# A change to a kernel

A Trainium2 kernel in raw Bass. Each change is traced through the code before it is run; then its result is given, and at the end why.

## The inputs

From the reference program:

~~~python
kernel_name = 'mk_gnn_resnorm_d1_gnn_r8_0c3a28'
_drawn_inputs = setup_inputs
def setup_inputs(seed: int=0):
    np.random.seed(seed)
    _w = jnp.asarray
    def _rec_inputs():
        import jax
        import jax.numpy as jnp
        _gk = jax.random.key(seed)
        x = -0.000202 + 1 * jax.random.normal(jax.random.fold_in(_gk, 1), (12500, 128), jnp.float32)
        src = jax.random.randint(jax.random.fold_in(_gk, 2), (200000,), 0, 12500, jnp.int32)
        dst = jnp.minimum((12500 * jax.random.uniform(jax.random.fold_in(_gk, 3), (200000,)) ** 2.0).astype(jnp.int32), 99999)
        _o = jnp.argsort(dst, stable=True)
        src = src[_o]
        dst = dst[_o]
        edge_attr_128 = 7.68618e-05 + 1.00005 * jax.random.normal(jax.random.fold_in(_gk, 11), (200000, 128), jnp.float32)
        return (x, src, dst, edge_attr_128)
    x, src, dst, edge_attr_128 = _rec_inputs()
    def _L0_gnn_setup():
        import jax, jax.numpy as jnp
        import numpy as np
        HIDDEN = 128
        HEADS = 8
        HEAD_DIM = HIDDEN // HEADS
        N_NODES = 6250
        N_EDGES = 62500
        key = jax.random.key(seed)
        ks = jax.random.split(key, 12)
        s = 1.0 / np.sqrt(HIDDEN)
        inp = {'edge_state': jax.random.normal(ks[0], (N_NODES, HIDDEN), jnp.float32), 'lg_edge_index': jax.random.randint(ks[1], (2, N_EDGES), 0, N_NODES, jnp.int64), 'angle_emb': jax.random.normal(ks[2], (N_EDGES, HIDDEN), jnp.float32), 'Wq': jax.random.normal(ks[3], (HIDDEN, HIDDEN), jnp.float32) * s, 'bq': jnp.zeros((HIDDEN,), jnp.float32), 'Wk': jax.random.normal(ks[4], (HIDDEN, HIDDEN), jnp.float32) * s, 'bk': jnp.zeros((HIDDEN,), jnp.float32), 'Wv': jax.random.normal(ks[5], (HIDDEN, HIDDEN), jnp.float32) * s, 'bv': jnp.zeros((HIDDEN,), jnp.float32), 'We': jax.random.normal(ks[6], (HIDDEN, HIDDEN), jnp.float32) * s, 'Wskip': jax.random.normal(ks[7], (HIDDEN, HIDDEN), jnp.float32) * s, 'bskip': jnp.zeros((HIDDEN,), jnp.float32), 'Wbeta': jax.random.normal(ks[8], (3 * HIDDEN, 1), jnp.float32) * s, 'ln_gamma': jnp.ones((HIDDEN,), jnp.float32), 'ln_beta': jnp.zeros((HIDDEN,), jnp.float32)}
        return inp
    _L0_gnn_all = _L0_gnn_setup()
    _L0_gnn_in = {k: v for k, v in _L0_gnn_all.items() if k in ('Wq', 'bq', 'Wk', 'bk', 'Wv', 'bv', 'We', 'Wskip', 'bskip', 'Wbeta', 'ln_gamma', 'ln_beta')}
    del _L0_gnn_all
    return {'x': x, 'src': src, 'dst': dst, 'edge_attr_128': edge_attr_128, 'L0_gnn_Wq': _L0_gnn_in['Wq'], 'L0_gnn_bq': _L0_gnn_in['bq'], 'L0_gnn_Wk': _L0_gnn_in['Wk'], 'L0_gnn_bk': _L0_gnn_in['bk'], 'L0_gnn_Wv': _L0_gnn_in['Wv'], 'L0_gnn_bv': _L0_gnn_in['bv'], 'L0_gnn_We': _L0_gnn_in['We'], 'L0_gnn_Wskip': _L0_gnn_in['Wskip'], 'L0_gnn_bskip': _L0_gnn_in['bskip'], 'L0_gnn_Wbeta': _L0_gnn_in['Wbeta'], 'L0_gnn_ln_gamma': _L0_gnn_in['ln_gamma'], 'L0_gnn_ln_beta': _L0_gnn_in['ln_beta']}
def setup_inputs(seed=0):
    import zlib
    import numpy as np
    out = dict(_drawn_inputs(seed))
    spreads = {'L0_gnn_bq': (0.0, 0.386),
     'L0_gnn_bk': (0.0, 0.8),
     'L0_gnn_bv': (0.0, 0.1),
     'L0_gnn_bskip': (0.0, 0.1),
     'L0_gnn_ln_gamma': (1.0, 0.2),
     'L0_gnn_ln_beta': (0.0, 0.1)}
    factors = {}
    for name, (base, spread) in spreads.items():
        noise = np.random.default_rng([zlib.crc32(name.encode()), seed]).standard_normal(out[name].shape)
        drawn = base * np.exp(spread * noise) if base else spread * noise
        out[name] = jnp.asarray(drawn.astype(out[name].dtype))
    for name, factor in factors.items():
        out[name] = (out[name] * factor).astype(out[name].dtype)
    return out
~~~

## The kernel

This version passes the check below. Parts that the changes do not touch are left out, as marked.

~~~python
import math
from contextlib import ExitStack
import concourse.bass as bass
from concourse import mybir
F32 = mybir.dt.float32
BF16 = mybir.dt.bfloat16
I32 = mybir.dt.int32
ALU = mybir.AluOpType
ACT = mybir.ActivationFunctionType
AX_X = mybir.AxisListType.X
RMAX = bass.bass_isa.ReduceOp.max
P = 128
H = 8
D = 16
C = H * D
N_NODES = 12500
N_EDGES = 200000
TILES_G = 4
EDGES_G = TILES_G * P
TILES_Q = 2 * TILES_G
PAIRS = 2 * -(-N_EDGES // (4 * EDGES_G))
# ... lines 22 to 27 stand in the diff
AC = C + H
PAIR = TILES_Q * P
FP = PAIRS // 2
FK = GROUPS // FP
LAG = 4
KEPT = 112
EPS = 1e-5
RANGE = 60.0
BIG = 1e30
TB = 3
TSLOTS = 4
TAB_ROUNDS = BLOCKS // TB
Q_ROUNDS = 4
ROUND = 4
KVQ_DMAS = 6
W_DMAS = 6
ZERO_DMAS = 11
ZERO_W = BLOCKS * AC // ZERO_DMAS
UNITS = OUT_BLOCKS // 2
ALL_UNITS = UNITS + 2
UW = 2 * P
CG = C + 1
STAGES = ("xr", "seen", "gate", "keep", "mix", "inv1", "off1", "unit", "turn", "bend", "back", "rows", "spread", "inv2",
          "off2", "norm", "out")
DELTAS = (0, 1, 0, 1, 0, 1, 0, 1, 1, 1, 0, 1, 0, 1, 0, 1, 1)
Q_UNITS = -(-ROWS // UW)
Q_AHEAD = 6
STEPS = PAIRS + 20
def plan():
    at, ready = {}, []
    p0 = 0
    for u in range(ALL_UNITS):
        if u < UNITS:
            done = PAIRS * math.sqrt(min(1.0, (u + 1) * UW / N_NODES))
# ... lines 62 to 68 stand in the diff
        for stage, delta in zip(STAGES, DELTAS):
            step += delta
            if stage == "out" and step + 2 <= PAIRS:
# ... lines 72 to 78 stand in the diff
    build = dict(zip(free, range(Q_AHEAD, Q_UNITS)))
    for q in range(PAIRS):
        rows = UW * max([Q_AHEAD] + [u + 1 for t, u in build.items() if t + 5 <= q])
        assert rows >= min(N_NODES + P, KEPT * (2 * q + 2) + P)
    return build
def build(nc, xT, x, eaT, srcT, dstT, dst, edgeT, w, out):
    ctx = ExitStack()
    with ctx:
        def sb(name, shape, dt=F32):
            return ctx.enter_context(nc.sbuf_tensor(name, shape, dt))
        def ps(name, shape):
            return ctx.enter_context(nc.psum_tensor(name, shape, F32))
        def sem(name):
            return ctx.enter_context(nc.semaphore(name))
        kv_tab = nc.dram_tensor("kv_tab", (ROWS, 2 * C), F32).ap()
        q_tab = nc.dram_tensor("q_tab", (ROWS, C), F32).ap()
        sum_tab = nc.dram_tensor("sum_tab", (ROWS, AC), F32).ap()
        first_tab = nc.dram_tensor("first_tab", (GROUPS, AC), F32).ap()
        max_tab = nc.dram_tensor("max_tab", (ROWS, H), F32).ap()
        rel_row = nc.dram_tensor("rel_row", (1, EDGES), BF16).ap()
        e_ps = [ps(f"e_ps{u}", [P, 512]) for u in range(2)]
        q_ps = [ps(f"q_ps{u}", [P, 512]) for u in range(2)]
        sum_ps = [ps(f"sum_ps{u}", [P, 512]) for u in range(2)]
        max_ps = ps("max_ps", [P, 512])
        neg_ps = max_ps[:, 256:257]
        wt_ps = ps("wt_ps", [P, 512])
        row_id = wt_ps[:, 256:257]
        wt = wt_ps[:, 0:2 * TILES_Q * H].rearrange("p (a t h) -> p a t h", a=4, t=TILES_G)
# ... lines 107 to 130 left out
        first = sb("first", [1, GROUPS])
        first_b = sb("first_b", [P, GROUPS])
# ... lines 133 to 139 left out
        kv = sb("kv", [P, 4, TILES_G, 2 * C])
# ... lines 141 to 145 left out
        dist_en = sb("dist_en", [P, 2, TILES_G, P], BF16)
        hot_en = sb("hot_en", [P, 4, TILES_G, P])
        kve = sb("kve", [P, 4, TILES_G, 2, C])
# ... lines 149 to 155 left out
        wv = sb("wv", [P, 4, TILES_G, AC])
        sums = sb("sums", [P, 4, AC])
# ... lines 158 to 168 left out
        alike = sb("alike", [FP, FK, GROUPS])
        lower = sb("lower", [FP, FK, GROUPS])
# ... lines 171 to 187 left out
        g_old = sums[:, 0, :]
        g_new = sums[:, 1, :]
# ... lines 190 to 211 left out
        u_sum = part(4, 2, AC)
# ... lines 213 to 229 left out
        assert carve[0] <= TILES * H
# ... lines 231 to 275 left out
        kv_ld = [sem(f"kv_ld{s}") for s in range(4)]
# ... lines 277 to 288 left out
        sums_ok = sem("sums_ok")
# ... lines 290 to 311 left out
        sums_st = sem("sums_st")
        rows_ld = [sem(f"rows_ld{p}") for p in range(2)]
# ... lines 314 to 357 left out
        g_ld = sem("g_ld")
        g_idx_ok = sem("g_idx_ok")
        g_get = [sem(f"g_get{k}") for k in range(4)]
        g_go = sem("g_go")
        g_pe = sem("g_pe")
        g_dve = sem("g_dve")
        g_act = sem("g_act")
        store_free = sem("store_free")
        wskip_ok = sem("wskip_ok")
        stats_in = sem("stats_in")
        block = ctx.enter_context(nc.Block())
        kv_rows = kv_tab.rearrange("(r p b) c -> p r (b c)", p=P, b=TB)
        ahead_rows = q_tab[0:Q_AHEAD * UW, :].rearrange("(r p b) c -> p r (b c)", p=P, b=TB)
        sum_rows = sum_tab.rearrange("(b p) c -> p b c", p=P)
        out_rows = out.rearrange("(b p) c -> p b c", p=P)
        dst_line = dst.rearrange("(one e) -> one e", one=1)
        later_rows = sum_tab[1:ROWS, :]
        sum_zero = sum_tab.rearrange("(p j) c -> p (j c)", p=P)
        rounds = PAIRS // ROUND
        tab_banks = [e_ps[0], e_ps[1], q_ps[0], q_ps[1], sum_ps[0], sum_ps[1]]
        G_OWN, G_EXP, G_WV, G_DVE = 4, 18, 20, 23
        H_DVE, H_ACT, H_PE = 14, 10, 3
        at, ready = plan()
        build = query_plan()
        SPOT_STEP = [t for t, us in at["xr"].items() if UNITS in us][0]
        def kve_head(q):
            return 3 * q + 1
        def head_rows(q):
# ... lines 386 to 391 stand in the diff
            return P if u < UNITS else FP
        def q_blocks(r):
            return min(2, BLOCKS - 2 * r)
        def q_rows(r):
            b = q_blocks(r)
            return q_tab[r * UW:r * UW + b * P, :].rearrange("(p b) c -> p b c", b=b)
        def unit_sums(u):
            return u_sum[:, u % 4, :, :] if u < UNITS else base[:, 2 * (u - UNITS):2 * (u - UNITS) + 2, :]
        xr_to = sum_ps[0][:, AC:AC + 2 * CG].rearrange("p (k c) -> p k c", k=2)
        turn_to = sum_ps[1][:, AC:AC + UW].rearrange("p (k c) -> p k c", k=2)
        spot_to = e_ps[0][:, 0:FK * FP].rearrange("p (k c) -> p k c", k=FK)
        late_to = e_ps[1][:, 0:UW].rearrange("p (k c) -> p k c", k=2)
        back_step = {u: t for t, us in at["back"].items() for u in us}
        def back_to(u):
            return late_to if back_step[u] >= PAIRS + 2 else turn_to
        @block.sync
        def _(sp):
            for k, name in enumerate(("Wk", "Wv", "Wq")):
                sp.dma_start(w_kvq[:, k * C:(k + 1) * C], w[name]).then_inc(kvq_ld, 16)
            for k, name in enumerate(("bk", "bv", "bq")):
                sp.dma_start(b_kvq[:, k * C:(k + 1) * C], w[name].partition_broadcast(P)).then_inc(kvq_ld, 16)
            def table_load(r):
                sp.dma_start(xt_buf[:, r % TSLOTS, :], xT[:, r * (TB * P):(r + 1) * (TB * P)]).then_inc(xt_ld[r % TSLOTS], 16)
            def table_store(r):
                sp.wait_ge(tab_ev, (r + 1) * TB)
                sp.dma_start(kv_rows[:, r:r + 1, :], tab_buf[:, r % TSLOTS, :, :].rearrange("p b c -> p (b c)").unsqueeze(1)
                             ).then_inc(tab_st[r % TSLOTS], 16)
            for r in range(TSLOTS):
# ... lines 420 to 452 left out
            def window(g):
                return sp.value_load(dst_all[0:1, g * TILES_G:g * TILES_G + 1], min_val=0, max_val=N_NODES)
            def load_edges(q):
                if q >= 2:
                    sp.wait_ge(e_ok, 2 * q - 2)
                sp.dma_start(ea[:, q % 2, :], eaT[:, q * PAIR:(q + 1) * PAIR]).then_inc(ea_ld[q % 2], 16)
            def load_row(q):
                if q >= 2:
                    sp.wait_ge(hotne_ok, 2 * q - 2)
                sp.dma_start(row_b[:, q % 2, :], rel_row[:, q * PAIR:(q + 1) * PAIR].to_broadcast([P, PAIR])
                             ).then_inc(row_ld[q % 2], 16)
            def load_queries(q):
                nodes = [window(2 * q + u) for u in range(2)]
                if q >= 2:
                    sp.wait_ge(q_ok, 2 * q - 2)
                    sp.sem_inc(store_free, 1)
                for u in range(2):
                    sp.dma_start(q_win[:, 2 * (q % 2) + u, :], q_tab[bass.ds(nodes[u], P), :]
                                 ).then_inc(qw_ld[q % 2], 16)
            def store(g):
                w0 = window(g)
                if g:
                    sp.wait_ge(sums_st, 16 * g)
                else:
                    sp.wait_ge(zero_st, 32)
                sp.sem_inc(store_free, 1)
                sp.wait_ge(sums_ok, g + 1)
                sp.dma_start(later_rows[bass.ds(w0, KEPT), :], sums[1:1 + KEPT, g % 4, :]).then_inc(sums_st, 16)
            def store_first(q):
                par = q % 2
                sp.dma_start(first_tab[2 * q:2 * q + 2, :].rearrange("(one u) c -> one u c", one=1),
                             sums[0:1, 2 * par:2 * par + 2, :]).then_inc(rows_st[par], 16)
            def load_firsts():
                for p in range(2):
# ... lines 487 to 493 stand in the diff
                    sp.wait_ge(back_mm, u - 7)
# ... lines 495 to 503 stand in the diff
            load_edges(0)
            sp.wait_ge(rel_st, 16)
            load_row(0)
            load_edges(1)
            load_row(1)
            sp.wait_ge(zeros_ok, 1)
            for row in (0, ROWS - P):
                sp.dma_start(sum_tab[row:row + P, :], zeros[:, 0:AC]).then_inc(zero_st, 16)
            sp.wait_ge(ahead_st, 16 * Q_ROUNDS)
            sp.wait_ge(flag_ok, 1)
            grouped = sp.value_load(flag[0:1, 0:1], min_val=0, max_val=1)
            with sp.If(grouped):
                for q in range(2):
                    load_queries(q)
# ... lines 518 to 523 stand in the diff
                    if 4 <= q < PAIRS + 4:
                        store(2 * q - 8)
                    if q - 5 in build:
                        queries_landed(build[q - 5])
                    if q < PAIRS:
                        load_queries(q)
                    if q - 4 in build:
                        store_queries(build[q - 4])
                    if q > 2 and q + 1 in build:
                        load_nodes(build[q + 1])
# ... lines 534 to 547 stand in the diff
                    sp.wait_ge(rows_out[p], 16 * ((UNITS + 3 - p) // 4))
                sp.wait_ge(spot_out, 16 * FK)
            with sp.Else():
                for r in range(Q_AHEAD, Q_UNITS):
                    load_nodes(r)
                    if r >= Q_AHEAD + 2:
                        store_queries(r - 2)
                for r in range(Q_UNITS - 2, Q_UNITS):
                    store_queries(r)
                for r in range(Q_UNITS - 4, Q_UNITS):
                    queries_landed(r)
                for p in range(2):
                    sp.wait_ge(ea_ld[p], 16)
                    sp.wait_ge(row_ld[p], 16)
                sp.wait_ge(zero_st, 32)
            sp.wait_ge(wide_ok, 1)
            general = sp.value_load(wide[0:1, 0:1], min_val=0, max_val=1)
            with sp.If(general):
                for k in range(ZERO_DMAS):
                    sp.dma_start(sum_zero[:, k * ZERO_W:(k + 1) * ZERO_W], zeros[:, :]).then_inc(g_init, 16)
                sp.wait_ge(g_low_ok, 1)
                sp.dma_start(max_tab.rearrange("(p j) h -> p (j h)", p=P), g_low).then_inc(g_init, 16)
                def tile_load(t):
                    sp.dma_start(g_ea, eaT[:, bass.ds(t * P, P)]).then_inc(g_ld, 16)
                    sp.dma_start(g_dst, dst_line[:, bass.ds(t * P, P)].to_broadcast([P, P])).then_inc(g_ld, 16)
                tile_load(0)
                with sp.Fori(1, TILES) as t:
                    for k in range(2):
# ... lines 576 to 586 left out
                    sp.wait_ge(h_st, 16 * b + 16)
                    sp.sem_inc(store_free, 1)
        @block.gpsimd
        def _(pool):
            pool.memset(zeros[:, :], 0.0).then_inc(zeros_ok, 1)
            pool.iota(iota_pn[:, :], [[-1, P]], base=0, channel_multiplier=1,
                      allow_small_or_imprecise_dtypes=True).then_inc(iota_ok, 1)
            pool.iota(iota_n[:, :], [[1, P]], base=0, channel_multiplier=0,
                      allow_small_or_imprecise_dtypes=True).then_inc(iota_ok, 1)
            pool.iota(part_id[:, :], [[0, 1]], base=0, channel_multiplier=1,
                      allow_small_or_imprecise_dtypes=True).then_inc(iota_ok, 1)
            pool.iota(pair_id[:, :], [[1, PAIRS]], base=0, channel_multiplier=-2,
                      allow_small_or_imprecise_dtypes=True).then_inc(iota_ok, 1)
            pool.wait_ge(setup, 9)
            pool.partition_all_reduce(bad_all[:, :], bad[:, 3:4], P, RMAX).then_inc(bad_ok, 1)
            pool.wait_ge(flag_ok, 1)
            grouped = pool.value_load(flag[0:1, 0:1], min_val=0, max_val=1)
            for r in range(TSLOTS):
                pool.wait_ge(tab_st[r], 16 * len(range(r, TAB_ROUNDS, TSLOTS)))
            def gather(q):
                par = q % 2
                for u in range(2):
                    s = 2 * par + u
                    for t in range(TILES_G):
                        if q >= 2 and u == 0 and t == 0:
                            pool.wait_ge(q_ok, 2 * (q - 2) + 2)
                            if q >= 3:
                                pool.wait_ge(kve_ok, kve_head(q - 3))
# ... lines 615 to 620 stand in the diff
                        ).then_inc(head_ld[q % 3] if u == t == 0 else kv_ld[s], 16)
            with pool.If(grouped):
                pool.wait_ge(ix_ld, 16)
                for q in range(PAIRS):
                    gather(q)
                pool.wait_ge(kve_ok, kve_count(GROUPS - 3))
                for k in range(FK):
                    pool.indirect_dma_start(
# ... lines 629 to 635 stand in the diff
                        in_offset=bass.IndirectOffsetOnAxis(ap=edge_i[:, 0, k:k + 1], axis=0),
                    ).then_inc(base_ld, 16)
            pool.wait_ge(wide_steps, 2)
            pool.partition_all_reduce(spread[:, 2:4], spread[:, 0:2], P, RMAX).then_inc(spread_ok, 1)
            with pool.If(grouped):
                pool.wait_ge(put_ok, 1)
                for p in range(4):
                    pool.wait_ge(rows_out[p], 16 * ((UNITS + 3 - p) // 4))
                for k in range(FK):
                    u = UNITS + k // 2
                    if k % 2 == 0:
                        pool.wait_ge(norm_ok, u + 1)
                    pool.indirect_dma_start(
                        out=out[:, :], out_offset=bass.IndirectOffsetOnAxis(ap=put_i[:, k:k + 1], axis=0),
                        in_=u_row[0:FP, u % 4, k % 2, :], in_offset=None, bounds_check=OUT_BLOCKS * P - 1, oob_is_err=False,
                    ).then_inc(spot_out, 16)
            pool.wait_ge(wide_ok, 1)
            general = pool.value_load(wide[0:1, 0:1], min_val=0, max_val=1)
            with pool.If(general):
                def tile_rows(t):
                    pool.sem_inc(g_go, 1)
                    pool.tensor_copy(g_idx[:, 0:1], src_all[:, bass.ds(t, 1)]).then_inc(g_idx_ok, 1)
                    pool.tensor_copy(g_idx[:, 1:2], dst_all[:, bass.ds(t, 1)]).then_inc(g_idx_ok, 1)
                    pool.wait_ge(g_idx_ok, 2 * t + 2)
                    pool.sem_inc(g_go, 1)
                    for k, (to, table, col) in enumerate(((g_kv, kv_tab, 0), (g_q, q_tab, 1), (g_old, sum_tab, 1),
                                                          (g_old_max[:, :], max_tab, 1))):
                        pool.indirect_dma_start(
# ... lines 664 to 684 left out
        def _(pe):
# ... lines 686 to 697 left out
            pe.matmul(max_ps[:, 0:GROUPS], ones_f[:, :], first[:, :], start=True, stop=True).then_inc(first_mm, 1)
# ... lines 699 to 707 left out
            def edge_part(q, par, u, i, first_use):
# ... lines 709 to 711 left out
                if not first_use:
                    pe.wait_ge(kve_ok, kve_count(g - 2))
                for t in range(TILES_G):
                    mm = pe.matmul(e_ps[u][:, t * P:(t + 1) * P],
                                   ea[:, par, (u * TILES_G + t) * P:(u * TILES_G + t + 1) * P], we[:, :],
                                   start=True, stop=True)
                mm.then_inc(e_ok, 1)
            def q_spread(q, par, u, i, first_use):
# ... lines 720 to 723 left out
                if not first_use:
                    pe.wait_ge(prod_ok, g - 1)
                for t in range(TILES_G):
# ... lines 727 to 742 left out
            seen = {"xr": 0, "turn": 0, "back": 0, "query": 0}
# ... lines 744 to 751 left out
            def project(u, t):
                m = height(u)
                if u < UNITS:
                    pe.wait_ge(rows_ld[u % 2], 32 * (u // 2 + 1))
                else:
                    pe.wait_ge(spot_ev, u - UNITS + 1)
                pe.wait_ge(sums_ok, min(2 * t - 3, GROUPS))
# ... lines 759 to 764 left out
                seen["xr"] = u + 1
            def turn_free(t):
                pe.wait_ge(sums_ok, min(2 * t - 2, GROUPS))
# ... lines 768 to 779 left out
            def turn_back(u, t):
# ... lines 781 to 783 left out
                if back_step[u] >= PAIRS + 2:
                    pe.wait_ge(kve_ok, kve_count(GROUPS - 1))
# ... lines 786 to 791 left out
            def node_sums(q, par, u, first_use=False):
                g = 2 * q + u
                s = 2 * par + u
                if u == 0:
                    if seen["xr"]:
                        pe.wait_ge(xr_ev, seen["xr"])
                    if seen["query"]:
                        pe.wait_ge(qrow_ev, seen["query"])
                    for n in due("xr", q + 1):
                        project(n, q + 1)
                    if q + 1 in build:
                        if q:
                            pe.wait_ge(sums_ok, 2 * q - 1)
                        make_queries(build[q + 1])
                else:
                    if seen["turn"]:
                        pe.wait_ge(bend_ok, seen["turn"])
                    if seen["back"]:
                        pe.wait_ge(row_ev, seen["back"])
                    for n in due("turn", q + 1):
                        turn(n, q + 1)
                    for n in due("back", q + 1):
                        turn_back(n, q + 1)
                pe.wait_ge(hoten_ok, g + 1)
                pe.wait_ge(denom_ok, q + 1)
                pe.wait_ge(wv_ok, g + 1)
                if not first_use:
                    pe.wait_ge(sums_ok, g - 1)
                for t in range(TILES_G):
                    mm = pe.matmul(sum_ps[u][:, 0:AC], hot_en[:, s, t, :], wv[:, s, t, :], start=(t == 0),
# ... lines 822 to 833 stand in the diff
                if spread:
                    max_spread(q - LAG + 1, 1 - par, q - 1, q - LAG + 1)
                if top:
                    top_row(q - 1, 1 - par, min(max(q - LAG + 2, 1), PAIRS - LAG))
            with pe.If(grouped):
                for u in range(2):
                    edge_part(0, 0, u, 0, True)
                for u in range(2):
                    q_spread(0, 0, u, 0, True)
                for u in range(2):
                    edge_part(1, 1, u, 0, False)
                top_row(0, 0)
                max_spread(0, 0, 1)
                for u in range(2):
                    q_spread(1, 1, u, 0, False)
                step(1, 1, 0, first_use=True, top=False, spread=False)
                step(2, 0, 1, spread=False)
                step(3, 1, 1, spread=False)
                for i in range(1, rounds - 1):
                    for k in range(ROUND):
                        step(ROUND * i + k, k % 2, (ROUND // 2) * i + k // 2)
                for q in range(PAIRS - ROUND, PAIRS):
                    step(q, q % 2, q // 2, last=q == PAIRS - 1, spread=q - LAG + 1 < PAIRS - LAG)
                for u in range(2):
                    node_sums(PAIRS - 1, 1, u)
                top_row(PAIRS - 1, 1, PAIRS - LAG)
                max_spread(PAIRS - 1, 1, PAIRS, PAIRS - LAG)
                def fix_sums():
                    pe.wait_ge(mask_ok, 2 * FK + 2)
                    pe.wait_ge(prod_ok, GROUPS)
                    pe.wait_ge(firsts_ok, 2)
                    for k in range(FK):
                        for m in range(FK):
                            mm = pe.matmul(q_ps[k // 2][0:FP, (k % 2) * AC:(k % 2 + 1) * AC], alike[:, m, k:GROUPS:FK],
                                           firsts[:, m, :], start=(m == 0), stop=(m == FK - 1))
                        mm.then_inc(fix_mm, 1)
                def spot_turn():
                    pe.wait_ge(spot_ld, 16 * FK)
                    pe.wait_ge(kve_ok, kve_count(GROUPS - 1))
# ... lines 873 to 875 left out
                for t in range(PAIRS + 1, STEPS):
                    for n in due("xr", t):
                        project(n, t)
                    for n in due("turn", t):
                        turn(n, t)
                    for n in due("back", t):
# ... lines 882 to 914 left out
        def _(act):
# ... lines 916 to 921 left out
            def edge_distance(q, u, first_use=False):
                g = 2 * q + u
                if not first_use:
                    act.wait_ge(hoten_ok, g - 1)
                for t in range(TILES_G):
                    last = act.activation(dist_en[:, u, t, :], iota_n[:, :], ACT.Abs,
                                          bias=neg_rel[:, bass.ds(g * TILES_G + t, 1)])
                last.then_inc(disten_ok, 1)
# ... lines 930 to 939 left out
            def weights(q, par, copies, reuse=True):
# ... lines 941 to 944 left out
                act.wait_ge(hotne_ok, min(2 * q + 4, GROUPS))
# ... lines 946 to 952 left out
            def sums_out(q, par, u, i=None):
                g = 2 * q + u
                act.wait_ge(sum_ok, g + 1)
                if i is not None:
                    act.wait_ge(sums_st, 16 * (g - 3))
                    act.wait_ge(rows_st[par], 16 * i)
                act.copy(sums[:, 2 * par + u, :], sum_ps[u][:, 0:AC]).then_inc(sums_ok, 1)
# ... lines 960 to 984 left out
            def gate_exp(u):
# ... lines 986 to 988 left out
                for k in range(2):
                    last = act.activation(u_gate[0:m, 1, u % 8, k:k + 1], u_gate[0:m, 0, u % 8, k:k + 1], ACT.Exp,
                                          scale=-1.0, bias=u_xr[0:m, u % 3, k, C:CG])
                last.then_inc(gexp_ok, 1)
            def keep(u):
                m = height(u)
                act.wait_ge(gate_ready, u + 1)
                for k in range(2):
                    last = act.mul(unit_sums(u)[0:m, k, 0:C], unit_sums(u)[0:m, k, 0:C], u_gate[0:m, 4, u % 8, k:k + 1])
                last.then_inc(keep_ok, 1)
# ... lines 999 to 1007 left out
            def normal(u, which, rows, done):
                m = height(u)
                act.wait_ge(off_ok[which], u + 1)
                for k in range(2):
                    last = act.activation(rows[0:m, k, :], rows[0:m, k, :], ACT.Identity,
                                          bias=u_off[0:m, which, u % 8, k:k + 1], scale=u_inv[0:m, which, u % 8, k:k + 1])
                last.then_inc(done, 1)
            def banks_out(t):
                for u in due("seen", t):
# ... lines 1017 to 1019 left out
                for u in due("bend", t):
                    bend(u)
                for u in due("rows", t):
                    fetch_rows(u)
            def unit_part(t):
                for u in due("seen", t):
                    gate_exp(u)
                for u in due("keep", t):
                    keep(u)
                for u in due("inv1", t):
                    inverse(u, 0)
                for u in due("inv2", t):
                    inverse(u, 1)
                for u in due("unit", t):
                    normal(u, 0, u_mix[:, u % 3, :, :], unit_ok)
                for u in due("norm", t):
                    normal(u, 1, u_row[:, u % 4, :, :], norm_ok)
            def spot_out_of_bank():
                act.wait_ge(spot_mm, 1)
                for v in range(2):
                    u = UNITS + v
# ... lines 1041 to 1059 left out
            with act.If(grouped):
# ... lines 1061 to 1074 left out
                for t in range(PAIRS, STEPS):
# ... lines 1076 to 1119 left out
        def _(dve):
# ... lines 1121 to 1141 left out
            dve.tensor_copy(first[:, :], dst_all[0:1, 0:TILES:TILES_G]).then_inc(setup, 1)
# ... lines 1143 to 1148 left out
            dve.tensor_copy(first_b[:, :], max_ps[:, 0:GROUPS]).then_inc(setup, 1)
# ... lines 1150 to 1156 left out
            rel3 = neg_rel[:, :].rearrange("p (g t) -> p g t", t=TILES_G)
            dve.tensor_tensor(rel3, first_b[:, :].unsqueeze(2).to_broadcast([P, GROUPS, TILES_G]), rel3,
# ... lines 1159 to 1184 left out
                                     ).then_inc(put_ok, 1)
            table_rows(14)
            dve.tensor_reduce(bad[:, 1:2], neg_rel[:, :], AX_X, ALU.min, negate=True).then_inc(low_ok, 1)
            dve.wait_ge(low_ok, 3)
            dve.tensor_scalar(bad[:, 1:2], bad[:, 1:2], float(-KEPT), None, ALU.add).then_inc(setup, 1)
            dve.wait_ge(setup, 8)
            dve.tensor_reduce(bad[:, 3:4], bad[:, 0:3], AX_X, ALU.max).then_inc(setup, 1)
            for r in range(15, TAB_ROUNDS):
                table_rows(r)
            dve.memset(eps_b[:, :], EPS).then_inc(eps_ok, 1)
            dve.wait_ge(w_ld, 16 * W_DMAS)
            dve.tensor_tensor(w_out[:, :], wbeta[:, 0, :], wbeta[:, 2, :], ALU.add).then_inc(gate_ok, 1)
            dve.tensor_tensor(w_skip[:, :], wbeta[:, 2, :], wbeta[:, 1, :], ALU.subtract).then_inc(gate_ok, 1)
            dve.wait_ge(gate_ok, 2)
            dve.tensor_tensor_reduce(skip_junk[:, :], wskip[:, 0:C], w_skip[:, :], 1.0, 0.0, ALU.mult, ALU.add,
                                     wskip[:, C:CG]).then_inc(wskip_ok, 1)
            dve.tensor_copy(skip_row[:, 0:C], bskip[0:1, :])
            dve.wait_ge(wskip_ok, 1)
            dve.tensor_tensor_reduce(skip_junk[0:1, :], bskip[0:1, :], w_skip[0:1, :], 1.0, 0.0, ALU.mult, ALU.add,
                                     skip_row[:, C:CG]).then_inc(wskip_ok, 1)
            dve.tensor_copy(bq_row[:, :], b_kvq[0:1, 2 * C:3 * C]).then_inc(bqrow_ok, 1)
            dve.wait_ge(ident_ok, 1)
            dve.tensor_scalar(ident2, ident[:, :], 2.0, None, ALU.mult).then_inc(ident2_ok, 1)
            dve.wait_ge(bad_ok, 1)
            dve.tensor_scalar(flag[:, :], bad_all[:, :], 0.0, None, ALU.is_le).then_inc(flag_ok, 1)
            dve.wait_ge(flag_ok, 1)
            grouped = dve.value_load(flag[0:1, 0:1], min_val=0, max_val=1)
            def keys_values(q, par, u, i, reuse):
# ... lines 1213 to 1219 stand in the diff
                if reuse:
                    dve.wait_ge(wv_ok, g - 3)
                e4 = e_ps[u][:, :].rearrange("p (t c) -> p t c", c=C).unsqueeze(2)
                if u == 0:
                    dve.tensor_tensor(kve[:, s, 0, :, :], head_rows(q).rearrange("p (a c) -> p a c", a=2),
# ... lines 1225 to 1231 stand in the diff
            def products(q, par, u, first_use):
                g = 2 * q + u
                s = 2 * par + u
                dve.wait_ge(q_ok, g + 1)
                dve.wait_ge(kve_ok, kve_count(g))
                if not (first_use and par == 0):
                    dve.wait_ge(logit_ok, g - 1)
                dve.tensor_tensor(prod[:, u, :].rearrange("p (t c) -> p t c", c=C),
                                  q_ps[u][:, :].rearrange("p (t c) -> p t c", c=C),
                                  kve[:, s, :, 0, :], ALU.mult).then_inc(prod_ok, 1)
            def logits(q, par, u):
                g = 2 * q + u
                dve.wait_ge(prod_ok, g + 1)
                if q >= ROUND:
                    dve.wait_ge(denom_ok, q - ROUND + 1)
                dve.tensor_reduce(ring[:, q % ROUND, u * (TILES_G * H):(u + 1) * (TILES_G * H)],
                                  prod[:, u, :].rearrange("p (h d) -> p h d", d=D), AX_X, ALU.add).then_inc(logit_ok, 1)
            def pair_top(q, par, reuse=True):
                dve.wait_ge(logit_ok, 2 * q + 2)
                if reuse:
                    dve.wait_ge(topT_ok, q - 1)
                dve.tensor_reduce(top[:, par:par + 1], ring[:, q % ROUND, :], AX_X,
                                  ALU.max).then_inc(top_ok, 1)
                dve.tensor_reduce(lows[:, bass.ds(q, 1)], ring[:, q % ROUND, :], AX_X,
                                  ALU.min, negate=True).then_inc(lows_ok, 1)
            def pair_max(q, par, spread):
                dve.wait_ge(topT_ok, q + 1)
# ... lines 1259 to 1265 left out
            def weighted(q, par, u, reuse):
# ... lines 1267 to 1271 left out
                dve.tensor_tensor(wv[:, s, :, 0:C].rearrange("p t (h d) -> p t h d", d=D),
                                  kve[:, s, :, 1, :].rearrange("p t (h d) -> p t h d", d=D),
                                  wt[:, s, :, :].unsqueeze(3).to_broadcast([P, TILES_G, H, D]),
# ... lines 1275 to 1283 left out
            def attention(u):
                m = height(u)
                rows = unit_sums(u)
                if u < UNITS:
                    dve.wait_ge(rows_ld[u % 2], 32 * (u // 2 + 1))
# ... lines 1289 to 1300 left out
                for k in range(2):
                    last = dve.tensor_tensor_reduce(u_junk[0:m, k, :], rows[0:m, k, 0:C], w_out[0:m, :], 1.0, 0.0, ALU.mult,
                                                    ALU.add, u_gate[0:m, 0, u % 8, k:k + 1])
                last.then_inc(score_ok, 1)
# ... lines 1305 to 1313 left out
            def statistics(u, which, rows):
                m = height(u)
                s = 2 * (u % 8)
                for k in range(2):
                    last = dve.bn_stats(u_bn[0:m, which, s + k, :], rows[0:m, k, :])
                last.then_inc(bn_ok[which], 1)
                dve.wait_ge(bn_ok[which], u + 1)
                for k in range(2):
                    last = dve.bn_aggr(u_mv[0:m, which, s + k, :], u_bn[0:m, which, s + k, :])
                last.then_inc(mv_ok[which], 1)
# ... lines 1324 to 1329 left out
            def mix(u):
# ... lines 1331 to 1334 left out
                for k in range(2):
                    last = dve.scalar_tensor_tensor(u_mix[0:m, u % 3, k, :], u_xr[0:m, u % 3, k, 0:C],
                                                    u_gate[0:m, 3, u % 8, k:k + 1], unit_sums(u)[0:m, k, 0:C],
                                                    ALU.mult, ALU.add)
                last.then_inc(mix_ok, 1)
# ... lines 1340 to 1344 left out
            def unit_part(t):
                for u in due("spread", t):
                    row_spread(u)
                for u in due("xr", t):
                    attention(u)
                for u in due("gate", t):
                    gate(u)
                for u in due("off1", t):
                    offset(u, 0)
                for u in due("off2", t):
                    offset(u, 1)
                for u in due("mix", t):
# ... lines 1357 to 1376 left out
            with dve.If(grouped):
# ... lines 1378 to 1426 left out
                for t in range(PAIRS, STEPS):
# ... lines 1428 to 1442 left out
            def general_tile(t):
# ... lines 1444 to 1457 left out
                assert done[0] == G_OWN
# ... lines 1459 to 1475 left out
                assert done[0] == G_EXP
# ... lines 1477 to 1481 left out
                assert done[0] == G_WV
# ... lines 1483 to 1488 left out
                assert done[0] == G_DVE
# ... lines 1490 to 1507 left out
                    tied(dve.tensor_scalar(h_gate[:, 4:5], h_gate[:, 3:4], -1.0, 1.0, ALU.mult, ALU.add), 7)
                    dve.wait_ge(h_act, H_ACT * b + 3)
                    tied(dve.scalar_tensor_tensor(h_mix, h_xr[:, 0:C], h_gate[:, 3:4], h_sum[:, 0:C], ALU.mult, ALU.add), 8)
                    tied(dve.bn_stats(h_bn, h_mix), 9)
                    dve.sem_inc(stats_in, 1)
                    tied(dve.bn_aggr(h_mv, h_bn), 10)
                    dve.wait_ge(h_act, H_ACT * b + 5)
                    tied(dve.scalar_tensor_tensor(h_var[:, 1:2], h_mv[:, 0:1], -1.0, h_var[:, 0:1], ALU.mult, ALU.mult), 11)
                    dve.wait_ge(h_pe, H_PE * b + 3)
                    tied(dve.bn_stats(h_bn, e_ps[0][:, 0:C]), 12)
                    dve.sem_inc(stats_in, 1)
                    tied(dve.bn_aggr(h_mv, h_bn), 13)
                    dve.wait_ge(h_act, H_ACT * b + 9)
                    tied(dve.scalar_tensor_tensor(h_var[:, 3:4], h_mv[:, 0:1], -1.0, h_var[:, 2:3], ALU.mult, ALU.mult), 14)
_WEIGHTS = ("Wq", "bq", "Wk", "bk", "Wv", "bv", "We", "Wskip", "bskip", "Wbeta", "ln_gamma", "ln_beta")
def kernel(**inputs):
    import numpy as np
    import concourse.bacc as bacc
    from concourse.bass_utils import run_bass_kernel_spmd
    x = np.zeros((ROWS, C), np.float32)
    x[:N_NODES] = inputs["x"]
    ea = np.zeros((C, EDGES), np.float32)
    ea[:, :N_EDGES] = np.asarray(inputs["edge_attr_128"]).T
    src = np.zeros(EDGES, np.int32)
    src[:N_EDGES] = inputs["src"]
    dst = np.full(EDGES, N_NODES, np.int32)
    dst[:N_EDGES] = inputs["dst"]
# ... lines 1535 to 1541 stand in the diff
        "x": x, "xT": np.ascontiguousarray(x.T), "eaT": ea,
        "srcT": np.ascontiguousarray(src.reshape(TILES, P).T),
        "dstT": np.ascontiguousarray(dst.reshape(TILES, P).T),
        "dst": dst, "edgeT": np.ascontiguousarray(edges.reshape(4, FP, FK).transpose(1, 0, 2)),
    }
    for name in _WEIGHTS:
        a = np.ascontiguousarray(inputs["L0_gnn_" + name])
        arrays["w_" + name] = a.reshape(-1) if name == "Wbeta" else a
    nc = bacc.Bacc("TRN2", target_bir_lowering=False, num_devices=1)
    aps = {n: nc.dram_tensor(n, a.shape, mybir.dt.from_np(a.dtype), kind="ExternalInput").ap()
           for n, a in arrays.items()}
    out = nc.dram_tensor("out", (OUT_BLOCKS * P, C), F32, kind="ExternalOutput").ap()
    build(nc, aps["xT"], aps["x"], aps["eaT"], aps["srcT"], aps["dstT"], aps["dst"], aps["edgeT"],
          {n: aps["w_" + n] for n in _WEIGHTS}, out)
    r = run_bass_kernel_spmd(nc, [arrays], core_ids=[0])
    return r.results[0]["out"][:N_NODES]
~~~

## The check

Each version is built for the chip and then run in the instruction-level simulator with its race detector on. The run must end, and the outputs must be finite and agree with the reference within bounds. A version can fail by a data race, a semaphore race, a deadlock, NaN or inf, wrong values, a read of memory that it has not written, or a refusal by the build. The simulator fills memory that was never written with NaN and refuses most reads of bytes that still belong to an earlier tile.

## Change 1, to the kernel above

~~~diff
--- before.py
+++ after.py
@@ -22,6 +22,8 @@
 GROUPS = 2 * PAIRS
 TILES = GROUPS * TILES_G
 EDGES = TILES * P
+REAL_TILES = -(-N_EDGES // P)
+REAL_GROUPS = -(-REAL_TILES // TILES_G)
 BLOCKS = 99
 ROWS = BLOCKS * P
 OUT_BLOCKS = 98
@@ -62,7 +64,7 @@
             p0 = max(p0 + 1, math.ceil(done + 5.2))
             if p0 < PAIRS + 4:
                 p0 += p0 % 2
-            ready.append(min(GROUPS, 2 * p0 - 8))
+            ready.append(min(REAL_GROUPS, 2 * p0 - 8))
         else:
             p0 += 1
         step = p0
@@ -72,7 +74,7 @@
                 step += 2
             at.setdefault(stage, {}).setdefault(step, []).append(u)
     last = max(max(steps) for steps in at.values())
-    assert last < STEPS and max(ready) == GROUPS
+    assert last < STEPS and max(ready) == REAL_GROUPS == GROUPS - 1
     return at, ready
 def query_plan():
     free = [t for t in range(1, PAIRS) if t not in plan()[0]["xr"]]
@@ -386,6 +388,8 @@
             return kv_spare[:, :] if q % 3 == 2 else kv[:, 2 * (q % 3), 0, :]
         def kve_count(g):
             return 3 * (g // 2) + 2 + g % 2
+        def real_tiles(g):
+            return max(0, min(TILES_G, REAL_TILES - g * TILES_G))
         def due(stage, t):
             return at[stage].get(t, [])
         def height(u):
@@ -487,7 +491,6 @@
                     sp.wait_ge(rows_st[p], 16 * (PAIRS // 2))
                 sp.dma_start(firsts[:, :, :], first_tab.rearrange("(p k) c -> p k c", k=FK)).then_inc(firsts_ld, 16)
             def load_unit(u):
-                sp.wait_ge(sums_st, 16 * ready[u])
                 if u >= 4:
                     sp.wait_ge(mix_ok, u - 3)
                 if u >= 8:
@@ -495,9 +498,10 @@
                 if u >= 2:
                     sp.wait_ge(att_ok, u - 1)
                     sp.wait_ge(xr_mm, u - 1)
-                sp.dma_start(u_sum[:, u % 4, :, :], sum_rows[:, 2 * u:2 * u + 2, :]).then_inc(rows_ld[u % 2], 16)
                 sp.dma_start(u_xt[:, u % 8, :, :], xT[:, u * UW:(u + 1) * UW].rearrange("p (k c) -> p k c", k=2)
                              ).then_inc(rows_ld[u % 2], 16)
+                sp.wait_ge(sums_st, 16 * ready[u])
+                sp.dma_start(u_sum[:, u % 4, :, :], sum_rows[:, 2 * u:2 * u + 2, :]).then_inc(rows_ld[u % 2], 16)
             def store_unit(u):
                 sp.wait_ge(norm_ok, u + 1)
                 sp.dma_start(out_rows[:, 2 * u:2 * u + 2, :], u_row[:, u % 4, :, :]).then_inc(rows_out[u % 4], 16)
@@ -518,6 +522,8 @@
                 for r in range(Q_AHEAD, Q_AHEAD + 3):
                     load_nodes(r)
                 load_row(2)
+                held = []
+                last_loads = {PAIRS + 4: [u for u in range(UNITS) if ready[u] == REAL_GROUPS]}
                 for q in range(2, STEPS):
                     if q < PAIRS:
                         load_edges(q)
@@ -534,14 +540,20 @@
                     if q + 1 < PAIRS:
                         load_row(q + 1)
                     if 4 <= q < PAIRS + 4:
-                        store(2 * q - 7)
+                        if 2 * q - 7 < REAL_GROUPS:
+                            store(2 * q - 7)
                         store_first(q - 4)
                     if q == PAIRS + 4:
                         load_firsts()
-                    for u in due("xr", q):
-                        if u < UNITS:
-                            load_unit(u)
-                    for u in due("out", q):
+                    for u in due("xr", q) if q < PAIRS + 4 else last_loads.pop(q, []):
+                        load_unit(u)
+                    late = due("out", q)
+                    if PAIRS < q < PAIRS + 4:
+                        held.extend(late)
+                        late = []
+                    elif q == PAIRS + 4:
+                        late = held + late
+                    for u in late:
                         if u < UNITS:
                             store_unit(u)
                 for p in range(4):
@@ -615,6 +627,8 @@
                         elif q >= 2 and t == 1 - u:
                             pool.wait_ge(kve_ok, kve_count(2 * q + u - 4))
                         tile = (2 * q + u) * TILES_G + t
+                        if tile >= REAL_TILES:
+                            continue
                         pool.indirect_dma_start(
                             out=head_rows(q) if u == t == 0 else kv[:, s, t, :], out_offset=None, in_=kv_tab[:, :],
                             in_offset=bass.IndirectOffsetOnAxis(ap=src_all[:, tile:tile + 1], axis=0),
@@ -629,7 +643,7 @@
                         out=spot_x[:, k, :], out_offset=None, in_=x[:, :],
                         in_offset=bass.IndirectOffsetOnAxis(ap=edge_i[:, 0, k:k + 1], axis=0),
                     ).then_inc(spot_ld, 16)
-                pool.wait_ge(sums_st, 16 * GROUPS)
+                pool.wait_ge(sums_st, 16 * REAL_GROUPS)
                 for k in range(FK):
                     pool.indirect_dma_start(
                         out=base[:, k, :], out_offset=None, in_=sum_tab[:, :],
@@ -822,12 +836,12 @@
                                    stop=(t == TILES_G - 1))
                 mm.then_inc(sum_ok, 1)
             def step(q, par, i, sums=True, first_use=False, last=False, top=True, spread=True):
+                if sums:
+                    for u in range(2):
+                        node_sums(q - 1, 1 - par, u, first_use)
                 if not last:
                     for u in range(2):
                         edge_part(q + 1, 1 - par, u, i + par, False)
-                if sums:
-                    for u in range(2):
-                        node_sums(q - 1, 1 - par, u, first_use)
                 if not last:
                     for u in range(2):
                         q_spread(q + 1, 1 - par, u, i + par, False)
@@ -1213,7 +1227,7 @@
                 g = 2 * q + u
                 s = 2 * par + u
                 if u:
-                    dve.wait_ge(kv_ld[s], 16 * TILES_G * (i + 1))
+                    dve.wait_ge(kv_ld[s], 16 * (TILES_G * i + real_tiles(g)))
                 else:
                     dve.wait_ge(head_ld[q % 3], 16 * (q // 3 + 1))
                 dve.wait_ge(e_ok, g + 1)
@@ -1225,7 +1239,7 @@
                                       e4[:, 0, :, :].to_broadcast([P, 2, C]), ALU.add).then_inc(kve_ok, 1)
                 a = 1 - u
                 if u == 0:
-                    dve.wait_ge(kv_ld[s], 16 * (TILES_G - 1) * (i + 1))
+                    dve.wait_ge(kv_ld[s], 16 * ((TILES_G - 1) * i + real_tiles(g) - 1))
                 dve.tensor_tensor(kve[:, s, a:TILES_G, :, :],
                                   kv[:, s, a:TILES_G, :].rearrange("p t (a c) -> p t a c", a=2),
                                   e4[:, a:TILES_G, :, :].to_broadcast([P, TILES_G - a, 2, C]), ALU.add).then_inc(kve_ok, 1)
@@ -1535,7 +1549,7 @@
     first = dst[::EDGES_G]
     stored = np.full(GROUPS, 2 * ROWS, np.int32)
     for u, groups in enumerate(plan()[1]):
-        if groups < GROUPS:
+        if groups < REAL_GROUPS:
             stored[u * FK] = first[groups]
     edges = np.stack([first, np.append(first[1:], 2 * ROWS), np.append(-1, first[:-1]), stored]).astype(np.int32)
     arrays = {
~~~

### Trace

1. Hunks in order.
 - Constants REAL_TILES, REAL_GROUPS.
 - `plan`: clamp of `ready`, and its assert.
 - `real_tiles(g)`.
 - `load_unit`: the `u_xt` DMA moves ahead of the `sums_st` wait and the `u_sum` DMA; both count on `rows_ld[u % 2]`.
 - SP loop: `held`, `last_loads`, one store skipped, late unit loads grouped, some `store_unit` calls postponed.
 - gather: padding tiles skipped (`kv`, `kv_ld`).
 - Pool: `sums_st` threshold.
 - PE `step`: `node_sums(q-1)` before `edge_part(q+1)` (`sum_ps`, `e_ps`).
 - DVE `keys_values`: `kv_ld` thresholds.
 - Host: `stored`.

2. Constants. 200000/2048 rounds up to 98, so PAIRS=196, GROUPS=392, TILES=1568. REAL_TILES=1563 and REAL_GROUPS=391, which equals GROUPS-1. `real_tiles(390)`=1563-1560=3 and `real_tiles(391)`=0. For the last units, `ceil(done + 5.2)` gives p0=198 for u=46, 200 for u=47 and 202 for u=48. `ready` is then 388, 391, 391, so the assert holds. The host's `stored` is unchanged, because the clamped ones are skipped as before.

3. Skipped gathers against the counts. Pair 195 has par 1. Group 390 uses s=2: t=0 counts on `head_ld[0]`, t=1 and t=2 on `kv_ld[2]`, t=3 is skipped. With i=97, DVE waits 16*(3*97+3-1)=16*293; the gathers give 97*3+2=293. Group 391 uses s=3: the wait is 16*(388+0) and 97 pairs of 4 give 388. For full groups the new formulas equal the old ones. The gather's `kve_ok` waits stand before `continue`, so none is lost. Counts agree.

4. What do the skipped slots hold? `kv[:, 2, 3, :]` and `kv[:, 3, :, :]` still hold pair 193's gathered rows, which earlier `kv_ld` counts covered. `head_rows` touches only t=0 of s=0 and s=2, or `kv_spare`. The data are written and finite. Padding edges have dst=12500, a row cut by `[:N_NODES]`; their logits use q=bq and normal keys, so the shift and the range test stay ordinary. No NaN source.

5. Is group 391's store needed? It would write rows 12501 to 12612. `store(390)` writes w0+1 to w0+112. Near the end there are about 8 edges per node, so 320 edges span about 40 nodes and w0 is about 12460. Rows up to about 12572 are therefore written, covering unit 48's last row, 12543. Row 12500, which the spot `base` gather reads for group 391, is also inside. Group 391's own first row still goes out by `store_first`. Rows from 12544 up are zeroed at the start. Nothing unwritten is read.

6. `sums_st` thresholds. The stores now total 391. `store(g)` needs 16*g with g at most 390; `sums_out` needs at most 16*388; Pool needs 16*391; units 47 and 48 need 16*391. All are reachable, and each store waits for the previous one, so a count names particular stores.

7. The moved wait in `load_unit`. The `u_xt` DMA still follows `back_mm`, which guards slot u%8, and also `att_ok` and `xr_mm`. Could `rows_ld` mix units u and u-2? `att_ok >= u-1` means attention(u-2) has passed its wait for its own 32. The consumer takes the full 32*(u//2+1). The Trainium skill says that an intermediate value does not tell which bytes have landed; none is used.

8. Loads at q=200. `for u in due("xr", q) if q < PAIRS + 4 else last_loads.pop(q, [])` gives [47, 48]. Units 49 and 50 come at 203 and 204, so they never reach `load_unit`. `load_unit(48)` waits for `att_ok >= 47` and `xr_mm >= 47` (unit 46, step 198), `mix_ok >= 45` (unit 44, step 196) and `back_mm >= 41` (unit 40, step 192). Unit 46 was loaded at q=198, so SP waits only for work whose inputs it has issued.

9. Postponed stores. `out` is p0+10, with 2 more when that stays within 196. Unit 41 (p0=188) is due at 198 and is held; unit 42 is due at 200. Who needs rows_out for unit 41? By slot u%4, unit 45, whose `rows` stage is at step 203. Step 198 work on any engine precedes that. Units 39 and 40 are stored at 196. No cycle, and the final `rows_out` counts are still met.

10. PE reorder. Step q now does node_sums(q-1), edge_part(q+1), q_spread(q+1). Suspicion: does node_sums(q-1) need anything that only edge_part(q+1) releases? It waits for `hoten_ok` 2q, `denom_ok` q and `wv_ok` 2q. These go back to logits(q-1), products(q-1), keys_values(q-1), and edge_part(q-1) and q_spread(q-1) from step q-2. As data, the chain is free. `top_row` and `max_spread` keep their place after node_sums.

11. The danger is DVE program order. keys_values(q+1,u) waits for `e_ok` of edge_part(q+1). It also has `dve.wait_ge(wv_ok, g - 3)`: for g=2q+2 that is 2q-1, so weighted(q-1,0) precedes it; for u=1 it is 2q, so weighted(q-1,1) precedes keys_values(q+1,1). This is because the pairs share `kve` slots. A cycle would need keys_values(q+1,0) queued between the two `weighted` calls. The DVE loop is left out. `weights` and `denom_ok` work per pair, so both `weighted` calls become ready together; the printed lines show no interleaving, but do not exclude it.

12. First trips: step(1) does node_sums(0) with `first_use`, then edge_part(2). edge_part(0), edge_part(1), q_spread(0) and q_spread(1) come earlier, so the same argument applies. The last step (195) has no edge_part.

13. SP against the new PE order. project(n, q) inside node_sums(q-1) needs SP's iteration q. There `load_edges(q)` needs `e_ok` 2q-2, which is edge_part(q-2), and `load_queries(q)` needs q_spread(q-2); both belong to step q-3. `load_row(q+1)` needs `hotne_ok` 2q, pair q-1, used by an earlier spread. `store(2q-7)` needs pair q-4. None needs edge_part(q+1).

14. PSUM: `sum_ps` and `e_ps` are different banks, and every evacuation wait travels with its function. The Trainium skill says matmuls start and complete in program order, so both orders keep each accumulation group whole.

15. Weighing: counts, stale slots, dropped store and postponed stores all close. The riskiest access is group 391's read of old `kv[:, 3]`, closed by pair 193's counted gathers. The remaining risk is a deadlock from the unseen DVE order in step 11. A pass is expected.

Verdict before the run: it passes the check (chance of passing: 75 in 100).

### Result

The version failed with a data race.

~~~text
RaceCondition: Single-core race (core 0)
WRITE(sums) without proper synchronization with prior op READ(sums) that updates rows_st1 to 1568, but this WRITE only waited on rows_st1 >= 1552. The prior op is SDMA packets on HWDGE queue of SP (qSPDynamicHW) engines 0 (#1682 on engine 0).
Prior Instruction I-15081 :  SP DMACopy out=[dt.float32@first_tab_set+53040:[[272, 1], [1, 272]]] in=[dt.float32@sums_set+272:[[544, 1], [1, 272]]] queue=qSPDynamicHW mode=Copy oob_is_err=True cce_op=AluOpType.bypass single_packet=False ant_dge_precooked=True  update:S[rows_st1]+=16
Current Instruction I-40901 : ACT TensorCopy wait:S[rows_st1]>=1552 out=[dt.float32@sums_set+408:[[544, 128], [1, 136]]] in=[dt.float32@sum_ps1_set:[[512, 128], [1, 136]]]  update:S[sums_ok]++1
~~~

## Trying a fix

The read is SP's DMA into `first_tab`: offset 53040 is 390 rows of 136, so it is `store_first(195)`, the last step of `rows_st1` to 1568 = 16*98. It reads slots 2 and 3 of `sums`. The write at 408 = 3*136 is ACT's `sums_out` of group 391 into slot 3; its 1552 = 16*97 rightly covers only pair 193. `store_first` has no wait of its own: it leaned on `sp.wait_ge(sums_ok, g + 1)` in `store(2q-7)`. The line `if 2 * q - 7 < REAL_GROUPS:` drops `store(391)`, so SP has seen only `sums_ok` 391 and may read slot 3 too early. A repair must supply 392 before that DMA; `store_first` is where the read stands. The skipped gathers keep their waits ahead of `continue`, and units 47 and 48 wait for `sums_st` themselves.

~~~diff
--- before.py
+++ after.py
@@ -484,4 +484,5 @@
                 sp.dma_start(later_rows[bass.ds(w0, KEPT), :], sums[1:1 + KEPT, g % 4, :]).then_inc(sums_st, 16)
             def store_first(q):
+                sp.wait_ge(sums_ok, 2 * q + 2)
                 par = q % 2
                 sp.dma_start(first_tab[2 * q:2 * q + 2, :].rearrange("(one u) c -> one u c", one=1),
~~~

For pair 195 the wait asks for 392, after which slots 2 and 3 hold groups 390 and 391. Elsewhere it repeats a wait already met. `sums_out` of group 391 needs `sums_st` 16*388 and `rows_st1` 1552, both issued by SP at q=197, so no cycle arises; the kernel before the change waited for 392 at the same q. The remaining risk is a second fault in the tail: held stores, late unit loads or a left-out line. Chance of passing: 86 in 100.

The patched version passed the check.

The run confirms the order: no race and no deadlock; the patched version was not run on a chip. The patch cures the fault, since the read of slots 2 and 3 now waits for 392, as before the change. The skipped store stays skipped, so nothing is given up. One phrase is wrong: "rightly covers only pair 193"; 16*97 counts all 97 odd pairs up to 193.

## Why change 1 failed

A wait orders what its own queue issues after it, so an instruction without one may rest on an earlier call's. In the failed version nothing in the printed code orders SP's read of slot 3 and ACT's write of it, on a chip either. Whether outputs suffer was not run: group 391 is all padding for node 12500, which `[:N_NODES]` cuts, so likely not, but the mask's lines are not printed.

The trace in hindsight. Step 5 went wrong. It asked whether the data of `store(391)` were needed and noted "Group 391's own first row still goes out by `store_first`", without asking what made that row ready. The skipped call carried a wait as well as a DMA.

Step 6 recounted only `sums_st`, and its check of `sums_out` left out the `rows_st` wait beside it. At i=97 that wait ends at pair 193's read, as it did before the change. Pair 195's read of slot 3 has to follow the write, and the count that lost its wait on SP was `sums_ok` 392, which step 6 did not look at.

Step 15 listed "dropped store" among the closed items and named the wrong riskiest access. The deadlock left open in step 11 did not occur in the run of the patched version. The arithmetic of steps 2, 3, 8 and 9 stands on recount.

To carry over. When a change skips a call, even on a single trip, list the waits inside that call and check which later instructions on the same queue, such as a neighbouring DMA with no wait of its own, depended on them.
